# A change to a kernel

A Trainium2 kernel in raw Bass. Each change is traced through the code before it is run; then its result is given, and at the end why.

## The kernel

This version passes the check below. Parts that the changes do not touch are left out, as marked.

~~~python
from contextlib import ExitStack
import numpy as np
import concourse.bass as bass
from concourse import mybir
ALU = mybir.AluOpType
ACT = mybir.ActivationFunctionType
F32 = mybir.dt.float32
BF16 = mybir.dt.bfloat16
I32 = mybir.dt.int32
AX_X = mybir.AxisListType.X
P = 128
HALF = 4
W4 = HALF * P
# ... lines 14 to 20 left out
CHUNK = 8
# ... lines 22 to 27 left out
def nth(i, part=1, of=1):
    return of * i + part
def build(nc, x, wqkv, wba, wo, ln1, ln2, w1, b1, w2, b2, gate_t, ecb, wd, sh_gu, sh_down,
          c_ident, c_incl, c_after, c_level, c_eye, c_restart, c_slot, out):
    B, T, D = x.shape
    H = wo.shape[1]
# ... lines 34 to 36 left out
    I = HP
    EG = E // NG
    HALVES = H // HALF
    STEPS = T // P
    TILES = B * STEPS
    GROUPS = TILES * HALVES
    CHUNKS = TILES // CHUNK
    RH = max(1, TILES // RT)
    NT = min(RT, TILES)
# ... lines 46 to 60 left out
    NQ = NK * H
    NL = len(LEVELS)
    NZ = 2 * H
    with ExitStack() as ctx:
        def sb(name, shape, dt=F32):
            return ctx.enter_context(nc.sbuf_tensor(name, shape, dt))
        def ps(name):
            return ctx.enter_context(nc.psum_tensor(name, [P, W4], F32))
        def dram(name, shape, dt=F32):
            return nc.dram_tensor(name, shape, dt, kind="Internal").ap()
        wqkv_sb = sb("wqkv_sb", [P, 3, H * P])
        wba_sb = sb("wba_sb", [P, 2 * H])
        wo_sb = sb("wo_sb", [P, H, P])
# ... lines 74 to 84 left out
        incl = sb("incl", [P, P])
        after = sb("after", [P, P])
# ... lines 87 to 91 left out
        below = sb("below", [P, P], BF16)
        onesb = sb("onesb", [P, P], BF16)
        earlier = sb("earlier", [P, P], BF16)
        slot_ids = sb("slot_ids", [P, 2])
        xn = sb("xn", [P, TILES, P])
        stat = sb("stat", [P, TILES, 6])
        mv = sb("mv", [P, TILES, 2])
        r0 = sb("r0", [P, CHUNK])
        r1 = sb("r1", [P, TILES])
        r2 = sb("r2", [P, TILES])
        beta = sb("beta", [P, TILES, H])
        la = sb("la", [P, TILES, H])
# ... lines 104 to 109 stand in the diff
        place = [0]
        def here(n):
            at = place[0]
            place[0] += n
            assert place[0] <= REGION, place[0]
            return region[:, at:at + n]
        n0 = here(2 * CHUNK * P).rearrange("p (a j d) -> p a j d", a=2, j=CHUNK)
        xnT = here(CHUNK * P).rearrange("p (j d) -> p j d", j=CHUNK)
        nTc = here(CHUNK * P).rearrange("p (j d) -> p j d", j=CHUNK)
        place[0] = KEEP
        zm = here(CHUNK * NZ).rearrange("p (t z) -> p t z", t=CHUNK)
        ez = here(CHUNK * NZ).rearrange("p (t z) -> p t z", t=CHUNK)
        nz = here(CHUNK * H).rearrange("p (t z) -> p t z", t=CHUNK)
# ... lines 123 to 157 left out
        owner_dram = dram("owner_scratch", (P, 2), I32)
        xs_dram = dram("xs_scratch", (SLOTS * P, P))
        ys_dram = dram("ys_scratch", (SLOTS * P, P))
        sh_dram = dram("sh_scratch", (TILES, P, P))
        s_dram = dram("s_scratch", (TILES, P, P))
# ... lines 163 to 170 left out
        place[0] = 0
        gath = here(4 * (TOPK + 1) * P).rearrange("p (a k d) -> p a k d", a=4, k=TOPK + 1)
        xres = here(4 * P).rearrange("p (a d) -> p a d", a=4)
        sres = here(4 * P).rearrange("p (a d) -> p a d", a=4)
        mix = here(2 * P).rearrange("p (a d) -> p a d", a=2)
        gsil = here(2 * P).rearrange("p (a d) -> p a d", a=2)
        fy = here(P)
        fo = here(2 * P).rearrange("p (a d) -> p a d", a=2)
        shx = sb("shx", [P, 2, P])
        shh = sb("shh", [P, 2, P])
        shy = sb("shy", [P, 2, P])
# ... lines 182 to 188 stand in the diff
        kT = sb("kT", [P, 4, W4])
        qT = sb("qT", [P, W4])
        qgT = sb("qgT", [P, 4, W4])
        rhsD = sb("rhsD", [P, W4])
        expD = sb("expD", [P, W4])
        decay = sb("decay", [P, W4])
        MA = sb("MA", [P, 4, HALF, 2, P])
        blkM = sb("blkM", [NQ, BASE, BASE])
        blkT = sb("blkT", [NQ, 2, BASE, BASE])
        blkP = sb("blkP", [NQ, BASE, BASE])
        base = sb("base", [P, 2, HALVES, HALF, P])
        blocks_dram = dram("blocks_scratch", (NK, H, BASE, BASE))
        inverted_dram = dram("inverted_scratch", (NK, 2 * H, BASE * BASE))
        Wt = sb("Wt", [P, 2, W4])
        Tm = sb("Tm", [P, W4])
        Qm = sb("Qm", [P, W4])
        S = sb("S", [P, B, H, P])
        R = sb("R", [P, W4])
        U = sb("U", [P, W4])
        OT = sb("OT", [P, 2, W4])
# ... lines 209 to 220 left out
        psA = [ps("psA0"), ps("psA1")]
# ... lines 222 to 224 left out
        psL = ps("psL")
        psLM = [psM, psL]
        Z0 = CHUNK * E
        def sem(name):
            return ctx.enter_context(nc.semaphore(name))
# ... lines 230 to 234 left out
        x_in = [sem(f"x_in{k}") for k in range(CHUNKS)]
# ... lines 236 to 254 left out
        decays_ready = sem("decays_ready")
# ... lines 256 to 269 left out
        zeros_ready = sem("zeros_ready")
        zeroed = sem("zeroed")
        scattered = sem("scattered")
        q_done = sem("q_done")
        k_done = sem("k_done")
        v_done = sem("v_done")
        q_ready = sem("q_ready")
        k_ready = sem("k_ready")
        v_ready = sem("v_ready")
        squares_ready = sem("squares_ready")
        sums_ready = sem("sums_ready")
# ... lines 281 to 290 stand in the diff
        rhsD_ready = sem("rhsD_ready")
        D_done = sem("D_done")
        expD_ready = sem("expD_ready")
        decay_ready = sem("decay_ready")
        products_done = sem("products_done")
        MA_ready = sem("MA_ready")
        diagonal_set = sem("diagonal_set")
        P_done = sem("P_done")
        Q_ready = sem("Q_ready")
        T_done = sem("T_done")
        W_done = sem("W_done")
# ... lines 302 to 312 left out
        OT_done = sem("OT_done")
# ... lines 314 to 358 left out
        def heads(t, n=HALF):
            return t.rearrange("p (h d) -> p h d", h=n)
        def along(t, n):
            return t.unsqueeze(len(t.shape)).to_broadcast([*t.shape, n])
        def across(t, n):
            return t.unsqueeze(1).to_broadcast([t.shape[0], n, t.shape[1]])
        def tile(s):
            return s // 2
        def dec_of(j, s):
            h0_ = (s % 2) * HALF
            return dec[:, j, tile(s), h0_:h0_ + HALF]
        early = [(wba_sb, wba), (ln1_sb, ln1), (gate_sb, gate_t), (ident, c_ident), (incl, c_incl), (after, c_after)]
# ... lines 371 to 375 left out
        def alive(s, total=GROUPS):
            return 0 <= s < total
# ... lines 378 to 381 left out
            p = s - SH0
            return p if 0 <= p < TILES // 2 else None
        def finals_at(s):
            return [t for t in range(TILES) if fslot(t) == s]
        @block.sync
        def _(sp):
            def rows(t):
                step = (t // B) * P
                return slice(step, step + P)
            def load_nT(t):
                sp.wait_ge(nT_out, nth(t // CHUNK, 16, 16))
# ... lines 393 to 398 stand in the diff
                for k in range(NK):
                    c = slice(k * BASE, (k + 1) * BASE)
                    sp.dma_start(blocks_dram[k].rearrange("h j i -> j h i"),
                                 MA[c, r:r + 2, :, 0, c].rearrange("j g h i -> j (g h) i")).then_inc(blocks_out, 16)
                sp.wait_ge(blocks_out, nth(t, 16 * NK, 16 * NK))
                sp.dma_start(blkM[:].rearrange("q j i -> q (j i)"),
                             blocks_dram.rearrange("k h j i -> (k h) (j i)")).then_inc(blocks_in, 16)
            def inverses_in_place(t):
                sp.wait_ge(block_steps, nth(t, 2 * BASE, 2 * BASE))
                for a in range(2):
                    sp.dma_start(inverted_dram[:, a * H:(a + 1) * H, :],
# ... lines 410 to 413 left out
                for k in range(NK):
                    c = slice(k * BASE, (k + 1) * BASE)
# ... lines 416 to 470 left out
                sp.dma_start(nT_dram[c * CHUNK:(c + 1) * CHUNK].rearrange("j p d -> p j d"), nTc).then_inc(nT_out, 16)
            load_x(0)
            for dst, src in early:
                sp.dma_start(dst[:], src).then_inc(early_weights, 16)
            sp.dma_start(wqkv_sb[:], wqkv).then_inc(first_weights, 16)
            for c in range(1, CHUNKS):
                load_x(c)
            for dst, src in loads:
                sp.dma_start(dst[:], src).then_inc(weights, 16)
            sp.dma_start(b2_sb[:], b2.partition_broadcast(P)).then_inc(weights, 16)
            sp.dma_start(ecb_sb[:], ecb.partition_broadcast(P)).then_inc(weights, 16)
# ... lines 482 to 487 stand in the diff
                blocks = even and alive(t, TILES)
                ft = tile(s - LAGF)
                qa, qb = batches_at(s)
                pa, pb = batches_at(s - 1)
                na, nb = batches_at(s + 1)
                for f in finals_at(s - 2):
                    store(f)
                if blocks:
                    blocks_to_partitions(t)
                if pb is not None:
                    store_batch(pb)
# ... lines 499 to 505 left out
                if s + 1 < CHUNKS:
                    spill_nT(s + 1)
                if s == min(3, CHUNKS):
                    sp.wait_ge(n0_turned, CHUNKS)
                    sp.wait_ge(logits_done, CHUNKS)
                    sp.wait_ge(nT_out, 16 * CHUNKS)
                    sp.dma_start(restart, c_restart).then_inc(restart_in, 16)
                if s == SCAT0:
                    owners()
                if shared_at(s - 1) is not None:
                    store_shared(shared_at(s - 1))
                if nb is not None:
# ... lines 518 to 523 stand in the diff
                    load_again(f)
                if blocks:
                    inverses_in_place(t)
            for f in finals_at(NSLOTS - 2):
                store(f)
            for k in range(2):
                sp.wait_ge(y_out[k], 16 * TILES // 2)
        @block.tensor
        def _(pe):
            def chunk_T(c):
                pe.wait_ge(n0_ready, nth(c))
                if c:
                    pe.wait_ge(xnT_ready, nth(c - 1, 2, 2))
                    pe.wait_ge(nTc_ready, nth(c - 1, 2, 2))
                for j in range(CHUNK):
                    last = nc.tensor.transpose(psB[j // HALF][:, (j % HALF) * P:(j % HALF + 1) * P], xn[:, c * CHUNK + j, :], ident[:])
                last.then_inc(xn_turned, 1)
                for j in range(CHUNK):
                    last = nc.tensor.transpose(psC[j // HALF][:, (j % HALF) * P:(j % HALF + 1) * P], n0[:, c % 2, j, :], ident[:])
                last.then_inc(n0_turned, 1)
            def chunk_z(c):
                pe.wait_ge(xnT_ready, nth(c, 2, 2))
                if c >= 2:
                    pe.wait_ge(decays_ready, nth(c - 2, 2, 2))
                bank = psLM[c % 2]
                for j in range(CHUNK):
                    last = nc.tensor.matmul(bank[:, j * E:(j + 1) * E], xnT[:, j, :], gate_sb[:], start=True, stop=True)
                last.then_inc(logits_done, 1)
                pe.wait_ge(nTc_ready, nth(c, 2, 2))
                for j in range(CHUNK):
                    last = nc.tensor.matmul(bank[:, Z0 + j * NZ:Z0 + (j + 1) * NZ], nTc[:, j, :], wba_sb[:], start=True, stop=True)
                last.then_inc(z_done, 1)
            def cum(c):
                pe.wait_ge(logalpha_ready, nth(c))
                bank = psLM[c % 2]
                n = CHUNK * H
                rhs = la[:, c * CHUNK:(c + 1) * CHUNK, :].rearrange("p t h -> p (t h)")
# ... lines 561 to 566 stand in the diff
                nc.tensor.matmul(psM[:, 0:E], onesb[:], seenA[:, 16 + TILES - 1, :], start=True, stop=False)
                nc.tensor.matmul(psM[:, 0:E], onesb[:], chosen[:, 17 + TILES - 1, :], start=False, stop=True).then_inc(counts_done, 1)
            def ranks(hh):
                if hh:
                    pe.wait_ge(ranks_taken, hh)
                else:
                    pe.wait_ge(counts_taken, 1)
                nc.tensor.matmul(psM[:, 0:NT * E], onesb[:], seenA[:, 16 + hh * NT:16 + (hh + 1) * NT, :].rearrange("p t e -> p (t e)"),
                                 start=True, stop=False)
                nc.tensor.matmul(psM[:, 0:NT * E], earlier[:], chosen[:, 17 + hh * NT:17 + (hh + 1) * NT, :].rearrange("p t e -> p (t e)"),
                                 start=False, stop=True).then_inc(ranks_done, 1)
            def begin():
                pe.wait_ge(early_weights, n_early)
# ... lines 580 to 584 left out
            def project(s, what, bank):
                half = s % 2
                return nc.tensor.matmul(psA[bank][:], nT[:, tile(s) % 4, :],
                                        wqkv_sb[:, what, half * W4:(half + 1) * W4], start=True, stop=True)
# ... lines 589 to 595 left out
                project(s, 1, 1).then_inc(k_done, 1)
            def project_v(s):
                pe.wait_ge(q_ready, nth(s))
                project(s, 2, 0).then_inc(v_done, 1)
            def turn_hat(which, bank):
                for h in range(HALF):
                    last = nc.tensor.transpose(psA[bank][:, h * P:(h + 1) * P], hat[:, which, h * P:(h + 1) * P], ident[:])
                return last
            def turn_kq(s):
                pe.wait_ge(hats_ready, nth(s, 1, 2))
                pe.wait_ge(k_ready, nth(s))
                turn_hat(0, 1).then_inc(k_turned, 1)
# ... lines 608 to 617 stand in the diff
                nc.tensor.matmul(psA[0][:], after[:], rhsD[:], start=True, stop=False)
                for h in range(HALF):
                    last = nc.tensor.matmul(psA[0][:, h * P:(h + 1) * P], identb[:], below[:], start=False,
                                            stop=h == HALF - 1)
                last.then_inc(D_done, 1)
            def products(s, part):
# ... lines 624 to 631 stand in the diff
                    nc.tensor.matmul(psA[part][:, j * 2 * P:j * 2 * P + P], kT[:, r, c], kT[:, r, c], start=True, stop=True)
                    last = nc.tensor.matmul(psA[part][:, j * 2 * P + P:(j + 1) * 2 * P], kT[:, r, c], qT[:, c], start=True, stop=True)
                last.then_inc(products_done, 1)
            def inv_P(s, l):
                if l:
                    pe.wait_ge(T_ready, nth(s, l, NL - 1))
                    pe.wait_ge(W_ready, nth(s, l, NL))
                else:
                    pe.wait_ge(base_ready, nth(tile(s), 16 * NK, 16 * NK))
                    if alive(s - 1):
                        pe.wait_ge(W_ready, nth(s - 1, NL, NL))
                for h in range(HALF):
                    c = slice(h * P, (h + 1) * P)
# ... lines 645 to 647 left out
            def inv_TW(s, l):
# ... lines 649 to 653 left out
                for h in range(HALF):
                    c = slice(h * P, (h + 1) * P)
                    last = nc.tensor.matmul(psB[1][:, c], W[h], Qm[:, c], start=True, stop=True)
                last.then_inc(T_done, 1)
                for h in range(HALF):
                    c = slice(h * P, (h + 1) * P)
# ... lines 660 to 687 left out
            def rec_U(s):
# ... lines 689 to 692 left out
                for h in range(HALF):
                    c = slice(h * P, (h + 1) * P)
                    last = nc.tensor.matmul(psC[1][:, c], Wt[:, s % 2, c], R[:, c], start=True, stop=True)
                last.then_inc(U_done, 1)
            def rec_out(s):
                pe.wait_ge(U_ready, nth(s))
                pe.wait_ge(qgT_ready, nth(s))
                r = s % 4
                for h in range(HALF):
                    hh = (s % 2) * HALF + h
                    c = slice(h * P, (h + 1) * P)
                    nc.tensor.matmul(psC[0][:, c], S[:, tile(s) % B, hh, :], qgT[:, r, c], start=True, stop=False)
                    last = nc.tensor.matmul(psC[0][:, c], U[:, c], MA[:, r, h, 1, :], start=False, stop=True)
                last.then_inc(OT_done, 1)
            def rec_dS(s):
                r = s % 4
                for h in range(HALF):
                    c = slice(h * P, (h + 1) * P)
# ... lines 711 to 761 left out
            def fin_x1(t):
# ... lines 763 to 765 left out
                for h in range(H):
                    gg = h // HALF
                    c = (h % HALF) * P
                    last = nc.tensor.matmul(psL[:, 256:384], OT[:, gg, c:c + P], wo_sb[:, h, :],
                                            start=(h == 0), stop=(h == H - 1))
# ... lines 771 to 787 left out
            for s in range(NSLOTS):
# ... lines 789 to 797 left out
                if s == min(2, CHUNKS):
# ... lines 799 to 803 left out
                if 1 <= s < CHUNKS:
                    chunk_z(s)
                if 2 <= s < CHUNKS + 1:
# ... lines 807 to 823 left out
                if s + 1 < CHUNKS:
# ... lines 825 to 843 left out
                if qb is not None:
                    moe_T(qb)
                if b:
                    inv_TW(bs, 1)
                if c:
                    rec_out(cs)
                if qb is not None:
                    moe_G(qb)
                if c:
                    rec_dS(cs)
                if f:
# ... lines 855 to 862 stand in the diff
                    ranks(0)
                if a:
                    decays(s)
                if sp_ is not None:
                    shared_Y(sp_)
                if b:
                    last_W(bs)
                if qb is not None:
                    moe_Y(qb)
                if a:
                    products(s, 0)
# ... lines 874 to 878 left out
        def _(act):
# ... lines 880 to 890 left out
            def chunk_nT(c):
# ... lines 892 to 895 left out
                for k in range(2):
                    nc.scalar.activation(nTc[:, k * HALF:(k + 1) * HALF, :], heads(psC[k][:]), ACT.Identity,
                                         bias=ln1_sb[:, 1:2], scale=ln1_sb[:, 0:1]).then_inc(nTc_ready, 1)
            def begin():
# ... lines 900 to 905 left out
                if CHUNKS > 1:
# ... lines 907 to 909 left out
                for i in range(part * ZEROS // of, (part + 1) * ZEROS // of):
                    act.dma_start(xs_dram[i * ZR:(i + 1) * ZR, :].rearrange("(p n) d -> p (n d)", p=P), zeros).then_inc(zeroed, 16)
            def gate_exps(c):
                act.wait_ge(z_ready, nth(c, 3, 3))
                if c:
                    act.wait_ge(sigmoid_ready, nth(c - 1, 2, 2))
                nc.scalar.activation(ez, zm, ACT.Exp, scale=-1.0).then_inc(expz_ready, 1)
                act.wait_ge(clamped, nth(c))
                sc = scores[:, c * CHUNK:(c + 1) * CHUNK, :]
                nc.scalar.activation(sc, sc, ACT.Exp, scale=-1.0).then_inc(exps_ready, 1)
                act.wait_ge(sigmoid_ready, nth(c, 1, 2))
# ... lines 921 to 938 stand in the diff
                    act.wait_ge(kdec_ready, nth(s - 2))
                nc.scalar.activation(qk[:, p, 1, :], psA[1][:], ACT.Silu).then_inc(k_ready, 1)
            def squares(s):
                act.wait_ge(k_ready, nth(s))
                if alive(s - 1):
                    act.wait_ge(k_turned, nth(s - 1))
                    act.wait_ge(q_turned, nth(s - 1))
                nc.scalar.activation(qk2.rearrange("p a d -> p (a d)"), qk[:, s % 2].rearrange("p a d -> p (a d)"), ACT.Square).then_inc(squares_ready, 1)
            def silu_v(s):
                act.wait_ge(v_done, nth(s))
                if alive(s - 4):
                    act.wait_ge(R_ready, nth(s - 4))
                nc.scalar.activation(v[:, s % 4, :], psA[0][:], ACT.Silu).then_inc(v_ready, 1)
            def copy_kT(s):
                act.wait_ge(k_turned, nth(s))
# ... lines 954 to 964 stand in the diff
                act.wait_ge(D_done, nth(s))
                if alive(s - 1):
                    act.wait_ge(decay_ready, nth(s - 1))
                nc.scalar.activation(expD[:], psA[0][:], ACT.Exp, scale=-1.0).then_inc(expD_ready, 1)
            def inv_W(s, l):
                act.wait_ge(W_done, nth(s, l + 1, NL))
                nc.scalar.copy(Wt[:, s % 2, :], psB[0][:]).then_inc(W_ready, 1)
            def last_W(s):
                act.wait_ge(W_done, nth(s, NL, NL))
                nc.scalar.copy(heads(Wt[0:HP, s % 2, :])[:, :, HP:P],
                               psB[0][0:HP, HALF * HP:W4].rearrange("p (h d) -> p h d", h=HALF)).then_inc(W_ready, 1)
# ... lines 976 to 980 left out
            def rec_OT(s):
                act.wait_ge(OT_done, nth(s))
                if alive(s - 2):
                    act.wait_ge(x1_done, nth(tile(s - 2)))
                nc.scalar.copy(OT[:, s % 2, :], psC[0][:]).then_inc(OT_ready, 1)
            def moe_xT(q):
                act.wait_ge(xs_turned, nth(q))
                nc.scalar.copy(xsT.rearrange("p j d -> p (j d)"), psM[:]).then_inc(xsT_ready, 1)
            def moe_silu(q):
                act.wait_ge(gu_done, nth(q))
                nc.scalar.activation(sgl, heads(psM[:])[:, :, 0:I], ACT.Silu).then_inc(sgl_ready, 1)
            def moe_y(q):
# ... lines 993 to 995 left out
                nc.scalar.copy(ey[:, q % 2].rearrange("p j d -> p (j d)"), psM[:]).then_inc(ey_ready, 1)
            def shared_xT(p):
                act.wait_ge(shx_turned, nth(p))
                nc.scalar.copy(shx[:].rearrange("p j d -> p (j d)"), psM[:, 0:2 * P]).then_inc(shx_ready, 1)
# ... lines 1000 to 1002 left out
            def shared_y(p):
# ... lines 1004 to 1006 left out
                nc.scalar.copy(shy[:].rearrange("p j d -> p (j d)"), psM[:, 0:2 * P]).then_inc(shy_ready, 1)
# ... lines 1008 to 1020 left out
            for s in range(NSLOTS):
# ... lines 1022 to 1042 left out
                if s + 1 < CHUNKS:
# ... lines 1044 to 1048 left out
                if c:
                    rec_U(cs)
                if qa is not None:
                    moe_y(qa)
                if a:
                    copy_kT(s)
                if qb is not None:
                    moe_xT(qb)
                if b:
                    inv_W(bs, 1)
                if c:
                    rec_OT(cs)
# ... lines 1061 to 1067 stand in the diff
                if 2 <= s < CHUNKS + 1:
                    decay_exps(s - 1)
                if s + 2 < CHUNKS:
                    chunk_n0(s + 2)
                if s < 2:
                    zero_rows(s, 2)
                if sp_ is not None:
                    shared_y(sp_)
                if b:
                    last_W(bs)
                if f:
                    fin_gelu(ft)
# ... lines 1080 to 1082 left out
        def _(dve):
            def begin():
# ... lines 1085 to 1089 left out
                nc.vector.tensor_tensor(earlier[:], incl[:], ident[:], ALU.subtract)
                nc.vector.tensor_scalar(below[:], incl[:], -BIG, BIG, ALU.mult, ALU.add).then_inc(constants_ready, 2)
                chunk_stats(0)
                if CHUNKS > 1:
# ... lines 1094 to 1096 left out
                if CHUNKS > 1:
# ... lines 1098 to 1114 left out
            def chunk_xn(c):
                dve.wait_ge(rstd_ready, nth(c, 2, 6))
                for j in range(CHUNK):
                    t = c * CHUNK + j
                    nc.vector.tensor_scalar(xn[:, t, :], xn[:, t, :], mv[:, t, 0:1], r1[:, t:t + 1],
                                            ALU.subtract, ALU.mult).then_inc(xn_ready, 1)
            def chunk_xnT(c):
# ... lines 1122 to 1124 left out
                for k in range(2):
                    nc.vector.tensor_copy(xnT[:, k * HALF:(k + 1) * HALF, :], heads(psB[k][:])).then_inc(xnT_ready, 1)
            def chunk_clamp(c):
                bank = psLM[c % 2]
                zp = bank[:, Z0:Z0 + CHUNK * NZ].rearrange("p (t z) -> p t z", t=CHUNK)
# ... lines 1130 to 1133 left out
                nc.vector.tensor_scalar(nz, zp[:, :, H:NZ], -1.0, 0.0, ALU.mult, ALU.max).then_inc(z_ready, 1)
                nc.vector.tensor_scalar(zm[:, :, 0:H], zp[:, :, 0:H], -80.0, None, ALU.max).then_inc(z_ready, 1)
                dve.wait_ge(z_ready, nth(c, 2, 3))
                nc.vector.scalar_tensor_tensor(zm[:, :, H:NZ], nz, 2.0, zp[:, :, H:NZ], ALU.mult, ALU.add).then_inc(z_ready, 1)
                nc.vector.tensor_scalar(scores[:, c * CHUNK:(c + 1) * CHUNK, :].rearrange("p t e -> p (t e)"), bank[:, 0:Z0],
                                        -80.0, None, ALU.max).then_inc(clamped, 1)
            def gates(c):
# ... lines 1141 to 1143 left out
                nc.vector.reciprocal(beta[:, c * CHUNK:(c + 1) * CHUNK, :], ez[:, :, 0:H]).then_inc(sigmoid_ready, 1)
            def gates_end(c):
                dve.wait_ge(logz_ready, nth(c))
                ts = slice(c * CHUNK, (c + 1) * CHUNK)
                nc.vector.tensor_tensor(la[:, ts, :], la[:, ts, :], nz, ALU.add).then_inc(logalpha_ready, 1)
            def router():
# ... lines 1150 to 1154 left out
                def choose(val, thr, k, n, m, mask, dst):
# ... lines 1156 to 1162 left out
                    step(nc.vector.tensor_tensor_scan(run[:, 0:NT * n], mask, eq[:, 0:NT * n], 0.0, ALU.mult, ALU.add))
                    step(nc.vector.tensor_tensor(u, u, cnt.unsqueeze(2).to_broadcast([P, NT, n]), ALU.add))
                    step(nc.vector.scalar_tensor_tensor(u, u, k + 0.5, q, ALU.is_lt, ALU.mult))
                    step(nc.vector.tensor_tensor(dst, u, g, ALU.add))
                def groups_scored(hh):
# ... lines 1168 to 1170 left out
                    dve.wait_ge(exps_ready, (hh + 1) * CHUNKS // RH)
                    step(nc.vector.tensor_scalar(sc, sc, 1.0, None, ALU.add))
                    step(nc.vector.reciprocal(sc, sc))
                def groups_chosen(hh):
# ... lines 1175 to 1182 left out
                    step(nc.vector.tensor_tensor(grouped, grouped, gt_groups[:].unsqueeze(3).to_broadcast([P, NT, NG, EG]), ALU.mult))
                def experts_chosen(hh):
                    ts = slice(hh * NT, (hh + 1) * NT)
                    sc = scores[:, ts, :]
# ... lines 1187 to 1191 left out
                    step(nc.vector.tensor_tensor(sc, sc, mine, ALU.mult))
# ... lines 1193 to 1195 left out
                    step(nc.vector.scalar_tensor_tensor(sc, sc, SCALE, along(winv, E), ALU.mult, ALU.mult))
# ... lines 1197 to 1207 left out
                def laid_out():
# ... lines 1209 to 1213 left out
                    step(nc.vector.tensor_tensor_scan(upto, ones[:, 0:E], tiles_f, 0.0, ALU.mult, ALU.add))
                    step(nc.vector.tensor_tensor(first, upto, tiles_f, ALU.subtract))
                    step(nc.vector.tensor_scalar(first, first, float(P), 1.0, ALU.mult, ALU.add))
                    step(nc.vector.tensor_tensor(owner, across(upto, 2), along(slot_ids[:], E), ALU.is_le))
                    step(nc.vector.tensor_reduce(ownsum, owner, AX_X, ALU.add))
                    nc.vector.tensor_scalar(owner_i[:], ownsum, float(E - 1), None, ALU.min).then_inc(owner_ready, 1)
                def placed(hh):
                    ts = slice(hh * NT, (hh + 1) * NT)
                    dve.wait_ge(ranks_done, nth(hh))
                    pm = posm[:, ts, :]
                    step(nc.vector.tensor_tensor(pm, psM[:, 0:NT * E].rearrange("p (t e) -> p t e", t=NT), across(first, NT), ALU.add))
                    dve.sem_inc(ranks_taken, 1)
                    step(nc.vector.tensor_tensor(pm, pm, chosen[:, 17 + hh * NT:17 + (hh + 1) * NT, :], ALU.mult))
# ... lines 1227 to 1233 left out
            def shares(k):
                nc.vector.tensor_tensor(pick, posm, along(posk[:, :, k], E), ALU.is_equal).then_inc(shares_ready, 1)
                dve.wait_ge(shares_ready, nth(k, 1, 3))
                nc.vector.tensor_tensor(weighed, pick, scores, ALU.mult).then_inc(shares_ready, 1)
# ... lines 1238 to 1240 left out
            def block_rows(t, which):
# ... lines 1242 to 1248 left out
                    step(nc.vector.tensor_copy(blkT[:, 0], eye[:]), 1)
                for j in which:
                    rest, left = BASE - 1 - j, j + 1
                    step(nc.vector.tensor_tensor(
                        blkP[:, 0:rest, 0:left],
                        blkM[:, j, left:BASE].unsqueeze(2).to_broadcast([NQ, rest, left]),
                        blkT[:, 0, j, 0:left].unsqueeze(1).to_broadcast([NQ, rest, left]), ALU.mult), 2 * j + 2)
                    step(nc.vector.tensor_tensor(blkT[:, 0, left:BASE, 0:left], blkT[:, 0, left:BASE, 0:left],
                                                 blkP[:, 0:rest, 0:left], ALU.subtract), 2 * j + 3)
                if which[-1] == BASE - 2:
                    nc.vector.tensor_copy(blkT[:, 1], blkT[:, 0].rearrange("q i j -> q j i")).then_inc(block_steps, 1)
# ... lines 1260 to 1271 stand in the diff
                nc.vector.tensor_tensor(heads(hat[:, 1, :]), heads(qk[:, p, 0, :]), along(rn[:, 0, 0:HALF], P),
                                        ALU.mult).then_inc(hats_ready, 1)
            def copy_Tq(s):
# ... lines 1275 to 1280 stand in the diff
                dve.wait_ge(decay_ready, nth(s))
                if alive(s - 4):
                    dve.wait_ge(OT_done, nth(s - 4))
                for part in range(2):
                    dve.wait_ge(products_done, nth(s, part + 1, 2))
                    d = decay[:, part * 2 * P:(part + 1) * 2 * P].rearrange("p (h i) -> p h i", h=2)
                    nc.vector.tensor_tensor(
                        MA[:, r, 2 * part:2 * part + 2, :, :],
                        psA[part][:].rearrange("p (h a i) -> p h a i", h=2, a=2),
                        d.unsqueeze(2).to_broadcast([P, 2, 2, P]), ALU.mult).then_inc(MA_ready, 1)
            def inv_Q(s, l):
# ... lines 1292 to 1295 left out
                nc.vector.tensor_tensor(heads(Qm[:]), heads(psB[0][:]), across(level[:, l, :], HALF), ALU.mult).then_inc(Q_ready, 1)
# ... lines 1297 to 1299 left out
            def last_Q(s):
                dve.wait_ge(P_done, nth(s, NL, NL))
                nc.vector.tensor_scalar(Qm[HP:P, 0:W4 // 2], psB[0][HP:P, 0:W4 // 2], -1.0, None,
                                        ALU.mult).then_inc(Q_ready, 1)
            def rec_R(s):
                dve.wait_ge(KS_done, nth(s))
                if tile(s) % CHUNK == 0:
                    dve.wait_ge(decays_ready, nth(tile(s) // CHUNK, 2, 2))
                d = dec_of(0, s)
                for h in range(HALF):
                    c = slice(h * P, (h + 1) * P)
                    last = nc.vector.scalar_tensor_tensor(R[:, c], psC[0][:, c], d[:, h:h + 1],
                                                          v[:, s % 4, c], ALU.mult, ALU.subtract)
                last.then_inc(R_ready, 1)
            def rec_S(s):
# ... lines 1315 to 1317 left out
                d = dec_of(2, s)
                for h in range(HALF):
                    c = slice(h * P, (h + 1) * P)
                    st = S[:, tile(s) % B, (s % 2) * HALF + h, :]
                    last = nc.vector.scalar_tensor_tensor(st, st, d[:, h:h + 1], psC[1][:, c], ALU.mult, ALU.add)
                last.then_inc(S_ready, 1)
            def moe_h(q):
                dve.wait_ge(sgl_ready, nth(q))
                nc.vector.tensor_tensor(eh, heads(psM[:])[:, :, I:2 * I], sgl, ALU.mult).then_inc(eh_ready, 1)
# ... lines 1327 to 1329 left out
            def shared_h(p):
                dve.wait_ge(shs_ready, nth(p))
                nc.vector.tensor_tensor(shh[:], psM[:].rearrange("p (j d) -> p j d", j=2)[:, :, P:2 * P], shh[:], ALU.mult).then_inc(shh_ready, 1)
# ... lines 1333 to 1345 left out
            def fin_h0(t):
                dve.wait_ge(x1rstd_ready, nth(t, 2, 2))
                nc.vector.tensor_scalar(h0[:], x1[:], fmv[:, 0:1], frstd[:, 1:2], ALU.subtract, ALU.mult).then_inc(h0_ready, 1)
            def fin_hT(t):
                dve.wait_ge(h0_turned, nth(t))
                nc.vector.tensor_scalar(hT2[:], psL[:, 384:512], ln2_sb[:, 0:1], ln2_sb[:, 1:2], ALU.mult, ALU.add).then_inc(hT_ready, 1)
# ... lines 1352 to 1357 left out
            def fin_out(t):
# ... lines 1359 to 1361 left out
                nc.vector.tensor_tensor(fy, sres[:, t % 4, :], gsil[:, t % 2, :], ALU.mult).then_inc(y_ready, 1)
# ... lines 1363 to 1366 left out
            def mixing(t):
# ... lines 1368 to 1372 left out
                for k in range(TOPK):
                    nc.vector.scalar_tensor_tensor(m, gath[:, t % 4, k, :], share[:, k, t:t + 1],
                                                   m if k else gath[:, t % 4, TOPK, :], ALU.mult, ALU.add).then_inc(mixed, 1)
# ... lines 1376 to 1379 left out
            for s in range(NSLOTS):
# ... lines 1381 to 1392 left out
                if 2 <= s < CHUNKS + 1:
# ... lines 1394 to 1400 left out
                if 1 <= s < CHUNKS:
# ... lines 1402 to 1420 left out
                if s + 1 < CHUNKS:
                    chunk_xnT(s + 1)
                if s + 2 < CHUNKS:
# ... lines 1424 to 1456 left out
                if s + 2 < CHUNKS:
# ... lines 1458 to 1460 left out
                if 1 <= s < CHUNKS:
# ... lines 1462 to 1479 left out
        def _(pool):
            def begin():
                pool.wait_ge(constants_ready, 2)
                chunk_rsqrt(0)
                if CHUNKS > 1:
                    chunk_rsqrt(1)
            def chunk_rsqrt(c):
                ts = slice(c * CHUNK, (c + 1) * CHUNK)
                var = mv[:, ts, 1]
# ... lines 1489 to 1493 left out
                nc.gpsimd.tensor_tensor(r1[:, ts], r0[:], nhalf[:], ALU.pow).then_inc(rstd_ready, 1)
                pool.wait_ge(rstd_ready, nth(c, 2, 6))
                nc.gpsimd.tensor_tensor(r0[:], var, r1[:, ts], ALU.mult).then_inc(rstd_ready, 1)
                pool.wait_ge(rstd_ready, nth(c, 3, 6))
                nc.gpsimd.tensor_tensor(r0[:], r0[:], r1[:, ts], ALU.mult).then_inc(rstd_ready, 1)
# ... lines 1499 to 1501 left out
                nc.gpsimd.tensor_tensor(r2[:, ts], r0[:], nhalf[:], ALU.pow).then_inc(rstd_ready, 1)
# ... lines 1503 to 1517 left out
            def fin_rsqrt(t):
                pool.wait_ge(x1stats_ready, nth(t, 2, 2))
                pool.sem_inc(passed, 1)
                nc.gpsimd.tensor_scalar(frstd[:, 0:1], fmv[:, 1:2], EPS, None, ALU.add).then_inc(x1rstd_ready, 1)
                pool.wait_ge(x1rstd_ready, nth(t, 1, 2))
                nc.gpsimd.tensor_tensor(frstd[:, 1:2], frstd[:, 0:1], nhalf[:, 0:1], ALU.pow).then_inc(x1rstd_ready, 1)
            def norms(s):
                half = s % 2
                hs = slice(half * HALF, (half + 1) * HALF)
                pool.wait_ge(sums_ready, nth(s))
                if tile(s) % CHUNK == 0:
# ... lines 1529 to 1552 stand in the diff
                nc.gpsimd.tensor_tensor(heads(kdec[:, s % 4, :]), heads(qk[:, s % 2, 1, :]),
                                        along(rn[:, 2, HALF:2 * HALF], P), ALU.mult).then_inc(kdec_ready, 1)
            def rhs_D(s):
                half = s % 2
                if alive(s - 1):
                    pool.wait_ge(D_done, nth(s - 1))
                nc.gpsimd.tensor_tensor(heads(rhsD[:]), across(incl[:], HALF),
                                        along(la[:, tile(s), half * HALF:(half + 1) * HALF], P), ALU.mult).then_inc(rhsD_ready, 1)
            def beta_decay(s):
                half = s % 2
                pool.wait_ge(expD_ready, nth(s))
                if alive(s - 1):
                    pool.wait_ge(MA_ready, nth(s - 1, 2, 2))
                nc.gpsimd.tensor_tensor(heads(decay[:]), heads(expD[:]),
                                        along(beta[:, tile(s), half * HALF:(half + 1) * HALF], P), ALU.mult).then_inc(decay_ready, 1)
# ... lines 1568 to 1575 left out
                if t:
                    pool.wait_ge(s_ready, nth(t - 1))
                nc.gpsimd.tensor_tensor(x1b[:], x1[:], b2_sb[:], ALU.add).then_inc(x1b_ready, 1)
            begin()
            for s in range(NSLOTS):
                a = alive(s)
                f = s % 2 == 0 and alive(s - LAGF)
                ft = tile(s - LAGF)
                mine = range(PER * (s - SCAT0), min(SCATS, PER * (s - SCAT0 + 1))) if s >= SCAT0 else range(0)
                most = -(-2 * len(mine) // 3)
                coming = finals_at(s + 1)
                if f:
# ... lines 1588 to 1594 stand in the diff
                for t in coming[0:1]:
                    gather(t)
                for i in mine[0:most]:
                    scatter(i)
# ... lines 1599 to 1604 stand in the diff
                for t in coming[1:2]:
                    gather(t)
                for i in mine[most:]:
                    scatter(i)
def kernel(**inputs):
    import concourse.bacc as bacc
    from concourse.bass_utils import run_bass_kernel_spmd
    a = {k.replace("L0_attn_", "a_").replace("L0_ffn_", "f_"): np.asarray(v) for k, v in inputs.items()}
    D = a["a_x"].shape[-1]
    H = a["a_Wb"].shape[1]
    F = a["a_W1"].shape[1]
    E, two_i, _ = a["f_experts_gate_up"].shape
    I = two_i // 2
# ... lines 1618 to 1629 left out
    arrays = dict(
# ... lines 1631 to 1633 left out
        wo=put(a["a_Wo"].reshape(H, P, D).transpose(1, 0, 2)),
# ... lines 1635 to 1649 left out
        c_eye=put(np.broadcast_to(np.eye(BASE, dtype=np.float32), (P // BASE * H, BASE, BASE))),
# ... lines 1651 to 1660 left out
~~~

## The check

Each version is built for the chip and then run in the instruction-level simulator with its race detector on. The run must end, and the outputs must be finite and agree with the reference within bounds. A version can fail by a data race, a semaphore race, a deadlock, NaN or inf, wrong values, a read of memory that it has not written, or a refusal by the build. The simulator fills memory that was never written with NaN and refuses most reads of bytes that still belong to an earlier tile. The race detector takes semaphore waits and drains, with what follows from them, as order. Queue order serves between TensorE's matmuls and transposes, except in the row-tile case below; on another engine it does not order a compute instruction's write after an earlier compute instruction's read, whatever the distance. It also counts as data races, when nothing orders them, two engines on one PSUM bank and 32-partition quadrant, reads included; two matmuls from different row tiles of one tiling mode into one bank and quadrant; and two Pool instructions in which different Q7 cores both read or both write the same 16 partitions, the cores being counted from each operand's start partition. A wait on an engine's compute instruction covers its earlier compute instructions. Most reads of SBUF or PSUM bytes last written under another tensor's name are refused, padding included.

## Change 1, to the kernel above

~~~diff
--- before.py
+++ after.py
@@ -104,6 +104,7 @@
         dec = sb("dec", [P, 3, TILES, H])
         nT = sb("nT", [P, 4, P])
         nT_dram = dram("nT_scratch", (TILES, P, P))
+        E_dram = dram("E_scratch", (TILES, H * P))
         REGION = 7424
         KEEP = 4736
         region = sb("region", [P, REGION])
@@ -182,7 +183,9 @@
         qk = sb("qk", [P, 2, 2, W4])
         ssq = sb("ssq", [P, 2 * HALF])
         rn = sb("rn", [P, 3, 2 * HALF])
-        hat = sb("hat", [P, 3, W4])
+        hat = sb("hat", [P, 2, W4])
+        Eb = sb("Eb", [P, 2, W4])
+        erow = sb("erow", [CHUNK * H, P])
         qk2 = hat[:, 0:2, :]
         v = sb("v", [P, 4, W4])
         kdec = sb("kdec", [P, 4, W4])
@@ -281,10 +284,13 @@
         norms_ready = sem("norms_ready")
         hats_ready = sem("hats_ready")
         kdec_ready = sem("kdec_ready")
-        qg_ready = sem("qg_ready")
+        cumT_done = sem("cumT_done")
+        erow_ready = sem("erow_ready")
+        erow_out = sem("erow_out")
+        E_in = [sem(f"E_in{k}") for k in range(2)]
+        beta_folded = sem("beta_folded")
         k_turned = sem("k_turned")
         q_turned = sem("q_turned")
-        qg_turned = sem("qg_turned")
         kT_ready = sem("kT_ready")
         qT_ready = sem("qT_ready")
         qgT_ready = sem("qgT_ready")
@@ -393,6 +399,14 @@
                 if alive(2 * (t - 4)):
                     sp.wait_ge(v_done, nth(2 * (t - 4) + 1))
                 sp.dma_start(nT[:, t % 4, :], nT_dram[t]).then_inc(nT_in[t % 4], 16)
+            def spill_E(c):
+                sp.wait_ge(erow_ready, nth(c))
+                sp.dma_start(E_dram[c * CHUNK:(c + 1) * CHUNK, :].rearrange("t (h i) -> (t h) i", h=H), erow[:]).then_inc(erow_out, 16)
+            def load_E(s):
+                sp.wait_ge(erow_out, nth(tile(s) // CHUNK, 16, 16))
+                if alive(s - 2):
+                    sp.wait_ge(qgT_ready, nth(s - 2))
+                sp.dma_start(Eb[:, s % 2, :], E_dram[tile(s), (s % 2) * W4:(s % 2 + 1) * W4].partition_broadcast(P)).then_inc(E_in[s % 2], 16)
             def blocks_to_partitions(t):
                 sp.wait_ge(diagonal_set, nth(2 * t + 1))
                 r = (2 * t) % 4
@@ -482,6 +496,9 @@
             spill_nT(0)
             for t in range(min(4, TILES)):
                 load_nT(t)
+            spill_E(0)
+            for k in range(2):
+                load_E(k)
             for s in range(NSLOTS):
                 even = s % 2 == 0
                 t = tile(s - 2)
@@ -518,6 +535,10 @@
                     load_rows(nb)
                 if qa is not None:
                     store_batch(qa)
+                if alive(s + 2) and tile(s + 2) % CHUNK == 0 and s % 2 == 0:
+                    spill_E(tile(s + 2) // CHUNK)
+                if alive(s + 2):
+                    load_E(s + 2)
                 if not even and alive(ft, TILES) and s >= LAGF:
                     store_s(ft)
                 for f in finals_at(s + 1):
@@ -561,6 +582,7 @@
                 nc.tensor.matmul(bank[:, Z0:Z0 + n], ones[:], rhs, start=True, stop=True)
                 nc.tensor.matmul(bank[:, Z0 + 2 * n:Z0 + 3 * n], incl[:], rhs, start=True, stop=True)
                 nc.tensor.matmul(bank[:, Z0 + 3 * n:Z0 + 4 * n], after[:], rhs, start=True, stop=True).then_inc(cum_done, 1)
+                nc.tensor.matmul(bank[0:n, 0:P], rhs, incl[:], start=True, stop=True).then_inc(cumT_done, 1)
             def counts():
                 pe.wait_ge(seen_ready, 1)
                 pe.wait_ge(clamped, RH)
@@ -608,10 +630,6 @@
                 pe.wait_ge(hats_ready, nth(s, 2, 2))
                 pe.wait_ge(v_ready, nth(s))
                 turn_hat(1, 0).then_inc(q_turned, 1)
-            def turn_qg(s):
-                pe.wait_ge(qg_ready, nth(s))
-                pe.wait_ge(kT_ready, nth(s))
-                turn_hat(2, 1).then_inc(qg_turned, 1)
             def decays(s):
                 pe.wait_ge(rhsD_ready, nth(s))
                 pe.wait_ge(qT_ready, nth(s))
@@ -624,8 +642,6 @@
                 if part == 0:
                     pe.wait_ge(kT_ready, nth(s))
                     pe.wait_ge(expD_ready, nth(s))
-                else:
-                    pe.wait_ge(qgT_ready, nth(s))
                 r = s % 4
                 for j in range(2):
                     c = slice((2 * part + j) * P, (2 * part + j + 1) * P)
@@ -855,8 +871,6 @@
                     fin_w1(ft)
                 if b:
                     last_P(bs)
-                if a:
-                    turn_qg(s)
                 if qb is not None:
                     moe_hT(qb)
                 if s == SCAT0 - 1:
@@ -921,18 +935,21 @@
                 nc.scalar.activation(la[:, c * CHUNK:(c + 1) * CHUNK, :], ez[:, :, H:NZ], ACT.Ln).then_inc(logz_ready, 1)
             def decay_exps(c):
                 act.wait_ge(cum_done, nth(c))
+                act.wait_ge(cumT_done, nth(c))
                 bank = psLM[c % 2]
                 n = CHUNK * H
                 ts = slice(c * CHUNK, (c + 1) * CHUNK)
                 nc.scalar.activation(dec[:, 0:2, ts, :], bank[:, Z0 + 2 * n:Z0 + 4 * n].rearrange("p (j t h) -> p j t h", j=2, t=CHUNK),
                                      ACT.Exp, scale=-1.0).then_inc(decays_ready, 1)
                 nc.scalar.activation(dec[:, 2, ts, :], bank[:, Z0:Z0 + n].rearrange("p (t h) -> p t h", t=CHUNK), ACT.Exp, scale=-1.0).then_inc(decays_ready, 1)
+                if c:
+                    act.wait_ge(erow_out, nth(c - 1, 16, 16))
+                nc.scalar.activation(erow[:], bank[0:n, 0:P], ACT.Exp, scale=-1.0).then_inc(erow_ready, 1)
             def silu_qk(s):
                 p = s % 2
                 act.wait_ge(q_done, nth(s))
                 if alive(s - 2):
                     act.wait_ge(hats_ready, nth(s - 2, 2, 2))
-                    act.wait_ge(qg_ready, nth(s - 2))
                 nc.scalar.activation(qk[:, p, 0, :], psA[0][:], ACT.Silu).then_inc(q_ready, 1)
                 act.wait_ge(k_done, nth(s))
                 if alive(s - 2):
@@ -954,11 +971,6 @@
                 if alive(s - 4):
                     act.wait_ge(KS_done, nth(s - 4))
                 nc.scalar.copy(kT[:, s % 4, :], psA[1][:]).then_inc(kT_ready, 1)
-            def copy_qgT(s):
-                act.wait_ge(qg_turned, nth(s))
-                if alive(s - 4):
-                    act.wait_ge(OT_done, nth(s - 4))
-                nc.scalar.copy(qgT[:, s % 4, :], psA[1][:]).then_inc(qgT_ready, 1)
             def exp_D(s):
                 if s % 2 == 0:
                     use_exp_and_ln()
@@ -1061,7 +1073,6 @@
                 if qb is not None:
                     moe_silu(qb)
                 if a:
-                    copy_qgT(s)
                     exp_D(s)
                 if 1 <= s < CHUNKS:
                     gate_exps(s)
@@ -1260,12 +1271,10 @@
             def sums(s):
                 dve.wait_ge(squares_ready, nth(s))
                 if alive(s - 1):
-                    dve.wait_ge(norms_ready, nth(s - 1, 5, 5))
+                    dve.wait_ge(norms_ready, nth(s - 1, 3, 3))
                 nc.vector.tensor_reduce(ssq[:], qk2.rearrange("p a (h d) -> p (a h) d", h=HALF), AX_X, ALU.add).then_inc(sums_ready, 1)
             def hats(s):
-                dve.wait_ge(norms_ready, nth(s, 2, 5))
-                if alive(s - 1):
-                    dve.wait_ge(qg_turned, nth(s - 1))
+                dve.wait_ge(norms_ready, nth(s, 2, 3))
                 p = s % 2
                 nc.vector.tensor_tensor(heads(hat[:, 0, :]), heads(qk[:, p, 1, :]), along(rn[:, 0, HALF:2 * HALF], P),
                                         ALU.mult).then_inc(hats_ready, 1)
@@ -1275,6 +1284,7 @@
                 dve.wait_ge(q_turned, nth(s))
                 if alive(s - 1):
                     dve.wait_ge(products_done, nth(s - 1, 2, 2))
+                    dve.wait_ge(qgT_ready, nth(s - 1))
                 nc.vector.tensor_copy(qT[:], psA[0][:]).then_inc(qT_ready, 1)
             def products(s):
                 r = s % 4
@@ -1529,24 +1539,25 @@
                     pool.wait_ge(logalpha_ready, nth(tile(s) // CHUNK))
                     pool.wait_ge(sigmoid_ready, nth(tile(s) // CHUNK, 2, 2))
                     pool.wait_ge(decays_ready, nth(tile(s) // CHUNK, 2, 2))
+                    if s % 2 == 0:
+                        ts = slice(tile(s), tile(s) + CHUNK)
+                        nc.gpsimd.tensor_tensor(dec[:, 1, ts, :], dec[:, 1, ts, :], beta[:, ts, :], ALU.mult).then_inc(beta_folded, 1)
+                        pool.wait_ge(beta_folded, nth(tile(s) // CHUNK))
                 if alive(s - 1):
                     pool.wait_ge(hats_ready, nth(s - 1, 2, 2))
                 pool.sem_inc(passed, 1)
                 nc.gpsimd.tensor_scalar(rn[:, 1, :], ssq[:], L2EPS, None, ALU.add).then_inc(norms_ready, 1)
-                pool.wait_ge(norms_ready, nth(s, 1, 5))
+                pool.wait_ge(norms_ready, nth(s, 1, 3))
                 nc.gpsimd.tensor_tensor(rn[:, 0, :], rn[:, 1, :], nhalf[:], ALU.pow).then_inc(norms_ready, 1)
-                pool.wait_ge(norms_ready, nth(s, 2, 5))
-                nc.gpsimd.tensor_tensor(rn[:, 2, 0:HALF], rn[:, 0, 0:HALF], dec_of(0, s), ALU.mult).then_inc(norms_ready, 1)
-                nc.gpsimd.tensor_tensor(rn[:, 1, 0:HALF], rn[:, 0, HALF:2 * HALF], dec_of(1, s), ALU.mult).then_inc(norms_ready, 1)
-                pool.wait_ge(norms_ready, nth(s, 4, 5))
-                nc.gpsimd.tensor_tensor(rn[:, 2, HALF:2 * HALF], rn[:, 1, 0:HALF],
-                                        beta[:, tile(s), hs], ALU.mult).then_inc(norms_ready, 1)
-                pool.wait_ge(norms_ready, nth(s, 5, 5))
-            def scale_q(s):
-                if alive(s - 1):
-                    pool.wait_ge(qg_turned, nth(s - 1))
-                nc.gpsimd.tensor_tensor(heads(hat[:, 2, :]), heads(qk[:, s % 2, 0, :]),
-                                        along(rn[:, 2, 0:HALF], P), ALU.mult).then_inc(qg_ready, 1)
+                pool.wait_ge(norms_ready, nth(s, 2, 3))
+                nc.gpsimd.tensor_tensor(rn[:, 2, HALF:2 * HALF], rn[:, 0, HALF:2 * HALF], dec_of(1, s), ALU.mult).then_inc(norms_ready, 1)
+                pool.wait_ge(norms_ready, nth(s, 3, 3))
+            def scale_qT(s):
+                pool.wait_ge(qT_ready, nth(s))
+                pool.wait_ge(E_in[s % 2], nth(s // 2, 16, 16))
+                if alive(s - 4):
+                    pool.wait_ge(OT_done, nth(s - 4))
+                nc.gpsimd.tensor_tensor(qgT[:, s % 4, :], qT[:], Eb[:, s % 2, :], ALU.mult).then_inc(qgT_ready, 1)
             def scale_k(s):
                 if alive(s - 4):
                     pool.wait_ge(dS_done, nth(s - 4))
@@ -1588,7 +1599,6 @@
                     fin_rsqrt(ft)
                 if a:
                     norms(s)
-                    scale_q(s)
                     rhs_D(s)
                 if f:
                     fin_bias(ft)
@@ -1599,6 +1609,7 @@
                 if s + 2 < CHUNKS:
                     chunk_rsqrt(s + 2)
                 if a:
+                    scale_qT(s)
                     scale_k(s)
                     beta_decay(s)
                     diagonal(s)
~~~

### Trace

1. The diff, in order.
- `E_dram` (TILES, H*P) is new.
- `hat` shrinks to 2 planes; `Eb` [P, 2, W4] and `erow` [CHUNK*H, P] are new.
- The qg semaphores go; `cumT_done`, `erow_ready`, `erow_out`, `E_in[2]` and `beta_folded` come.
- SP gains `spill_E` and `load_E`, called before the loop and at the end part of slots.
- PE `cum` gains a matmul into `bank[0:n, 0:P]`; `turn_qg` and its calls go; `products` part 1 loses its `qgT_ready` wait.
- ACT `decay_exps` waits for `cumT_done` and writes `erow`; `silu_qk` loses a wait; `copy_qgT` goes.
- DVE: norms counts go from 5 to 3; `hats` loses a wait; `copy_Tq` gains `qgT_ready`.
- Pool: `dec` plane 1 is folded with beta, `norms` is shortened, and `scale_qT` replaces `scale_q`.

2. Sizes. `s // 2` is the tile and `HALVES = H // HALF` with HALF 4, so H = 8, n = 64, P = 128. The new matmul contracts 128 partitions and gives [64, 128] with `rhs` stationary: entry (t h, i) is the sum over j of la[j,t,h] * incl[j,i]. That is the cumulative sum transposed, and the exp with scale -1 matches `dec[:, 0]`. Operands are legal. `E_dram` rows (t h), columns i, agree with a row of H*P, and the half slice `(s % 2) * W4` takes four heads.

3. Does the cumT output fall on live logits? `chunk_clamp(c)` reads `bank[:, 0:Z0]` on DVE before `gates_end(c)` increments `logalpha_ready`, and `cum` waits for that. It closes. The other `cum` results end at Z0 + 4n = Z0 + 256; E is left out, and E = 32 would make that exactly 512 with Z0 = 256, above the 128 new columns.

4. Does start=True of the cumT matmul harm the earlier three? The Trainium skill's PSUM page says it clears written-bits over the bank and quadrants, not data. Nothing accumulates there, so the data stay. ACT now waits for both `cum_done` and `cumT_done`, so no PE write meets its read in that group.

5. Norms counts: add gives 1, pow gives 2, product with `dec_of(1, s)` gives 3 per s. Waits use (1,3), (2,3), (3,3). `sums` waits nth(s-1,3,3). Consistent. The beta fold happens at s = 0, 16, and so on, when `tile(s) % CHUNK == 0`, over the 8 tiles of the chunk, waited with `nth(tile // CHUNK)`. kdec then carries rn * dec1 * beta, as before. It closes.

6. scale_qT: `qT_ready`, `E_in[s % 2]` at 16*(s//2)+16, and OT_done(s-4) precede the write. `copy_Tq(s+1)` waits for `qgT_ready(s)` before overwriting qT. `load_E(s+2)` waits for `qgT_ready(s)` before overwriting Eb. Each E_in has one DMA in flight per slot parity. qgT values are hat q transposed times exp along i, equal to the old scaling. Closes.

7. Preamble: `spill_E(0)` waits for erow_ready 1 from `decay_exps(0)`. The loop calls only `decay_exps(s - 1)` from s = 2, so chunk 0 is handled on left-out earlier lines; pool `norms(0)` already needs it. Its inputs, x loads and weights, are issued earlier on SP. No cycle is visible.

8. Is the reuse of `erow` paced properly? ACT: `if c: act.wait_ge(erow_out, nth(c - 1, 16, 16))`. For c = 1 at slot 2 it needs 16, from the preamble spill. For c = 2 at slot 3 it needs nth(1,16,16) = 32. The second increment comes from `spill_E(1)`, issued by SP only when `tile(s + 2) % CHUNK == 0 and s % 2 == 0`, that is s + 2 = 16, s = 14.

9. Can SP reach slot 14 while ACT stands in slot 3? SP slot 4 has `load_E(6)`, which waits for `qgT_ready` 5, from `scale_qT(4)`. That needs `qT_ready(4)`, so `q_turned(4)`, and `turn_kq(4)` waits for `v_ready(4)`, which is `silu_v(4)` on ACT in slot 4. ACT is in order and still at the wait in slot 3. The cycle is ACT slot 3 -> spill_E(1) -> SP slot 4 -> ACT slot 4. It holds if chunk 2 exists, so CHUNKS >= 3.

10. How many chunks? TILES is not printed. `seenA[:, 16 + TILES - 1]` and `chosen[:, 17 + ...]` carry 16 and 17 entries of padding, which suits a prefix with shifts up to 16 and so 32 tiles. `ranks(hh)` has a path for a second half. `if c >= 2` in `chunk_z` and `chunk_n0(s + 2)` under `s + 2 < CHUNKS` are both idle or pointless at 2 chunks. TILES = 32 and CHUNKS = 4 fit best; with CHUNKS = 2 the wait in step 8 never exceeds 16.

11. Another place: `chunk_z(c)` for c >= 2 waits for decays_ready nth(c-2,2,2), which comes before the `erow` activation's read of the same bank. For c = 2 the PE has already waited for slot-0 ACT work after `decay_exps(0)`. For c = 3 the read is in ACT slot 2 after `exp_D(2)`; whether `project_v(3)`, which waits for `q_ready(3)`, precedes `chunk_z(3)` stands in left-out lines. This is a possible race only.

12. Removed waits: `silu_qk` without qg_ready still has hats_ready(s-2), and qk plane 0 is now read only by hats and squares. `products` part 1 needs psA[1] free, covered by kT_ready waited in part 0. SBUF falls by 2 KiB for hat and rises by 4 KiB plus 512 bytes, a small growth.

13. Weighing: the step 9 cycle is certain on every schedule given three or more chunks, and the evidence points to four. The race of step 11 is only possible. The forecast is a hang, with a pass as the alternative if there are just two chunks.

Verdict before the run: it deadlocks (chance of passing: 14 in 100).

### Result

The version failed with a data race.

~~~text
PsumBankConflict: PSUM bank conflict (core 0): PE WRITE(psL) and the earlier Activation READ(psL) both use PSUM bank 7, partitions 0-31, and nothing orders them: the earlier instruction is Activation instruction #87 and engine PE is only synchronized with Activation instructions through #86.
Prior Instruction I-14243 : ACT Activation wait:S[erow_out]>=16 out=[dt.float32@erow_set:[[128, 64], [1, 128]]] in=[dt.float32@psL_set:[[512, 64], [1, 128]], 0, -1, 0] func=ActivationFunctionType.Exp  update:S[erow_ready]++1
Current Instruction I-5371 :  PE Matmult wait:S[decays_ready]>=4 out=[dt.float32@psL_set:[[512, 128], [1, 32]]] in=[dt.float32@gate_sb_set:[[32, 128], [1, 32]], dt.float32@region_set+2048:[[7424, 128], [1, 128]]] start_tensor_calc=True stop_tensor_calc=True tile_size=(128, 128) tile_position=(0, 0) 
~~~

## Trying a fix

Step 11 names it: decays_ready>=4 is `chunk_z(3)`, passing before `erow` reads psL (Activation #87). The wait must cover `erow_ready`, both banks. Steps 8 and 9 also hold, four chunks being proven: `spill_E(1)` comes too late on SP, so ACT should issue the spill itself.

~~~diff
--- before.py
+++ after.py
@@ -400,7 +400,4 @@
                     sp.wait_ge(v_done, nth(2 * (t - 4) + 1))
                 sp.dma_start(nT[:, t % 4, :], nT_dram[t]).then_inc(nT_in[t % 4], 16)
-            def spill_E(c):
-                sp.wait_ge(erow_ready, nth(c))
-                sp.dma_start(E_dram[c * CHUNK:(c + 1) * CHUNK, :].rearrange("t (h i) -> (t h) i", h=H), erow[:]).then_inc(erow_out, 16)
             def load_E(s):
                 sp.wait_ge(erow_out, nth(tile(s) // CHUNK, 16, 16))
@@ -497,5 +494,4 @@
             for t in range(min(4, TILES)):
                 load_nT(t)
-            spill_E(0)
             for k in range(2):
                 load_E(k)
@@ -536,6 +532,4 @@
                 if qa is not None:
                     store_batch(qa)
-                if alive(s + 2) and tile(s + 2) % CHUNK == 0 and s % 2 == 0:
-                    spill_E(tile(s + 2) // CHUNK)
                 if alive(s + 2):
                     load_E(s + 2)
@@ -566,5 +560,5 @@
                 pe.wait_ge(xnT_ready, nth(c, 2, 2))
                 if c >= 2:
-                    pe.wait_ge(decays_ready, nth(c - 2, 2, 2))
+                    pe.wait_ge(erow_ready, nth(c - 2))
                 bank = psLM[c % 2]
                 for j in range(CHUNK):
@@ -946,4 +940,6 @@
                     act.wait_ge(erow_out, nth(c - 1, 16, 16))
                 nc.scalar.activation(erow[:], bank[0:n, 0:P], ACT.Exp, scale=-1.0).then_inc(erow_ready, 1)
+                act.wait_ge(erow_ready, nth(c))
+                act.dma_start(E_dram[c * CHUNK:(c + 1) * CHUNK, :].rearrange("t (h i) -> (t h) i", h=H), erow[:]).then_inc(erow_out, 16)
             def silu_qk(s):
                 p = s % 2
~~~

`erow_ready` follows both `decays_ready` increments on ACT, so the new wait covers all three reads of the bank. Each spill is now issued by the engine that waits for it, one in flight, so `erow` is reused without SP and the counts 16 per chunk stand. No space is added. What remains is a hidden fault in left-out lines, such as another early user of psM or psL, or the order around `load_E`. A pass is likelier. Chance of passing: 82 in 100.

The patched version passed the check.

The pass confirms that waiting for `erow_ready` closes the psL race; it was not run on a chip. The patch cures both faults, but the hunks were not run apart, so the hang and its cure are argued from the code. The message shows at least four chunks, not exactly four. ACT now waits for its own `erow` activation before later work. `counts` names no `erow_ready` in its printed waits on psM; whatever orders it there stands in left-out lines.

## Why change 1 failed

The deciding rule, that every reader of a bank and quadrant be ordered before PE writes it, comes from the check. The Trainium skill's PSUM page agrees: a TensorE write meeting a ScalarE read there raises PSUM_COLLISION, and readers mostly get wrong data. The columns also overlap, and a chip can be harmed when the two overlap in time. Before the change both bank reads of `decay_exps` carried `decays_ready`, so its count covered the last one.

The trace in hindsight. Step 11 found the place and the right order, but left it as "a possible race only", resting on whether `project_v(3)` came first. Step 13 then ranked the step 9 cycle above it. The printed wait was enough for strong suspicion, since nothing in `chunk_z` covers the `erow` read. The ranking also ignored timing: ACT first stalls at `decay_exps(2)` in slot 3, and just before it runs `gate_exps(3)`, whose `z_ready` wait needs `chunk_clamp(3)` to read what `chunk_z(3)` writes. So the racing matmul is met before the machine can stall.

Step 11 quoted no wait for its claim that PE is already past `decay_exps(0)` for c = 2. The run met `chunk_z(2)` before `chunk_z(3)` and reported no conflict there, so nothing speaks against the claim.

The cycle of steps 8 and 9 looks real from the code but was not run to its end. The place of `silu_v` in ACT's loop, on which step 9 leans, stands in left-out lines.

To carry over. When a change adds a later read of a PSUM bank and quadrant on one engine, recount the wait of the next writer there on another engine: a semaphore raised by the former last read does not by itself cover the new one. Where a hang is also found, compare the slots at which each fault is met.
